# A change to a kernel

A Trainium2 kernel in raw Bass. Each change is traced through the code before it is run; then its result is given, and at the end why.

## The inputs

The reference program's inputs, by name, type and shape:

~~~text
x: float32 [3125, 96]
src: int32 [100000]
dst: int32 [100000]
edge_attr_16: float32 [100000, 16]
L0_gnn_bias1: float32 [96]
L0_gnn_bias2: float32 [96]
L0_gnn_gamma: float32 [96]
L0_gnn_beta: float32 [96]
L1_gnn_W_self1: float32 [96, 96]
L1_gnn_W_neigh1: float32 [96, 96]
L1_gnn_b1: float32 [96]
L1_gnn_W_self2: float32 [96, 96]
L1_gnn_W_neigh2: float32 [96, 96]
L1_gnn_b2: float32 [96]
L2_gnn_W1: float32 [96, 96]
L2_gnn_att_src1: float32 [96]
L2_gnn_att_dst1: float32 [96]
L2_gnn_b1: float32 [96]
L2_gnn_W2: float32 [96, 96]
L2_gnn_att_src2: float32 [96]
L2_gnn_att_dst2: float32 [96]
L2_gnn_b2: float32 [96]
L2_gnn_gn_weight: float32 [96]
L2_gnn_gn_bias: float32 [96]
L2_gnn_gn_mean_scale: float32 [96]
~~~

## The kernel

This version passes the check below. Parts that the changes do not touch are left out, as marked.

~~~python
from collections import namedtuple
from contextlib import ExitStack, contextmanager
import concourse.bass as bass
from concourse import mybir
F32, F16 = mybir.dt.float32, mybir.dt.float16
I32 = mybir.dt.int32
ALU = mybir.AluOpType
ACT = mybir.ActivationFunctionType
AX = mybir.AxisListType.X
P = 128
N = 3125
E = 100000
C = 96
NT = -(-N // P)
NP = NT * P
LAST = N - (NT - 1) * P
G = 5
NG = NT // G
EP, EF = 125, E // 125
EVEN = EP // 16 * 16
SRC_TILE = 0xF80
W = 16
NW = -(-N // W)
WT = 5
WE = WT * P
STEP = 25
NS = EF // STEP
SLICES = 4
LEAD = STEP
KEYS = LEAD + E + WE
CODES = NT * W
HALF = 0.5
RANGES = ((0, 6), (2, 10), (5, 15), (9, 16), (12, 16))
FROM = [lo * NT for lo, hi in RANGES]
WIDE = [(hi - lo) * NT + (hi - lo) * NT % 2 for lo, hi in RANGES]
PIECES = [[(lo * NT, min(hi, seen) * NT), (max(lo, seen) * NT, hi * NT)] if lo < seen < hi else [(lo * NT, hi * NT)]
# ... lines 37 to 48 stand in the diff
UNIT = 0.25
LN_EPS = 1e-5
class Chain:
    def __init__(self, eng, sem):
        self.eng, self.sem, self.n, self.reg, self.per = eng, sem, 0, None, 0
    def value(self):
        return self.n if self.reg is None else self.reg * self.per + self.n
    def __call__(self, ins):
        ins.then_inc(self.sem, 1)
        self.n += 1
        self.eng.wait_ge(self.sem, self.value())
    def lag(self, ins):
        ins.then_inc(self.sem, 1)
        self.n += 1
        self.eng.wait_ge(self.sem, self.value() - 1)
    def later(self, ins):
        ins.then_inc(self.sem, 1)
        self.n += 1
    def all(self):
        self.eng.wait_ge(self.sem, self.value())
    def loop(self, reg, per):
        self.reg, self.per, self.n0 = reg, per, self.n
    def end(self, trips):
        assert self.n - self.n0 == self.per, (self.n, self.n0, self.per)
        self.reg, self.n = None, self.n0 + trips * self.per
def semaphores(nc, k, phase, names):
    held = namedtuple(phase, names)(*[nc.alloc_semaphore(f"{phase}_{n}") for n in names.split()])
    k.held.extend(held)
    return held
@contextmanager
def phases(nc):
    with ExitStack() as c:
        with ExitStack() as inner:
            yield c, inner.enter_context(nc.Block())
def flat(ap):
    return ap.rearrange("p a b -> p (a b)")
def pieces(array):
    return (array[0:EVEN * EF].rearrange("(p f) -> p f", p=EVEN),
            array[EVEN * EF:E].rearrange("(p f) -> p f", p=EP - EVEN))
def load_windows(nc, k, d, eng, engine, load, keys, windows, landed):
    for at in range(0, len(windows), ADDRESSES):
        some = windows[at:at + ADDRESSES]
        _, starts = nc.values_load_multi_w_load_instructions(
            k.start_i[0:1, some[0]:some[-1] + 1], engines=[engine], min_val=0, max_val=STEP * EP * NS,
            skip_runtime_bounds_check_because="a start is STEP times a count of at most EP * NS samples")
        for w, start in zip(some, starts):
            i = w - FIRST[load]
            eng.dma_start(keys[2 * i:2 * i + 2, load % 2, :], d.keys[:, bass.ds(start, WE)]).then_inc(landed, 16)
def build_adjacency(nc, k, d, c):
    def sb(name, shape, dt):
        return c.enter_context(nc.sbuf_tensor(name, shape, dt))
    def sem(name):
        k.held.append(nc.alloc_semaphore(name))
        return k.held[-1]
    k.start_i = sb("start_i", [1, NW], I32)
    window_keys = sb("window_keys", [P, 2, WE], F32)
    unpacked = sb("unpacked", [P, 2, 2, MOST * WT, 2], F16)
    own = sb("own", [P, MOST * WT], F32)
    rows_iota = sb("rows_iota", [P, P], F16)
    codes_iota = sb("codes_iota", [P, CODES + 2], F16)
    bound = sb("bound", [P, NW], F16)
    hot_row = sb("hot_row", [P, 2, QUAD * WT, P], F16)
    hot_code = sb("hot_code", [P, 2, QUAD * sum(WIDE)], F16)
    negative = sb("negative", [P, 2, MOST], F32)
    distance = sb("distance", [P, 2, QUAD, WIDE[-1]], F16)
    node_stats = sb("node_stats", [P, NT, 6], F32)
    part_sum = sb("part_sum", [P, NT], F32)
    zeros = sb("zeros", [P, P], F16)
    sample_i = sb("sample_i", [P, NS], I32)
    sample = sb("sample", [P, NS, 2], F16)
    total = sb("total", [1, 1], F32)
    missed = k.start_i[0:1, 0:1]
    def early(t, dt, n):
        return k.ADJ[0:EP, t, 0:2 * n].bitcast(dt)
    dst, src, row_i, tile_i = (early(t, I32, EF) for t in range(4))
    dst_scaled, row_f, code_f = (early(t, F32, EF) for t in range(4, 7))
    below = [k.ADJ[0:EP, 7 + s, 0:NS // SLICES * NW] for s in range(SLICES)]
    pads = k.ADJ[0:1, 7 + SLICES, 0:4 * (LEAD + WE)].bitcast(F32).rearrange("p (e n) -> p e n", e=2)
    counts = c.enter_context(nc.psum_tensor("counts", [P, 2 * HELD, 512], F32))
    keys_ps = c.enter_context(nc.psum_tensor("keys_ps", [P, 512], F32))
    degree_ps = c.enter_context(nc.psum_tensor("degree_ps", [P, 512], F32))
    count_ps, total_ps = degree_ps[0:1, 0:NW], keys_ps[0:1, 0:NT]
    dst_in, src_in, x_in, keys_out = sem("dst_in"), sem("src_in"), sem("x_in"), sem("keys_out")
    pads_ready, x_pad, iotas, idents = sem("pads_ready"), sem("x_pad"), sem("iotas"), sem("idents")
    scaled_ready, rows_ready, rows_f_ready, codes_ready = (
        sem("scaled_ready"), sem("rows_ready"), sem("rows_f_ready"), sem("codes_ready"))
    below_ready, count_ready, starts_ready = sem("below_ready"), sem("count_ready"), sem("starts_ready")
    window_in = [sem(f"window_in{n}") for n in range(len(LOADS))]
    keys_turned, keys_unpacked = sem("keys_turned"), sem("keys_unpacked")
    hot_ready, counted, stored = sem("hot_ready"), sem("counted"), sem("stored")
    distance_ready, act_hot_ready = sem("distance_ready"), sem("act_hot_ready")
    stats_ready = sem("stats_ready")
    degree_ready, out_deg_ready, total_ready, flag_ready = (
        sem("degree_ready"), sem("out_deg_ready"), sem("total_ready"), sem("flag_ready"))
    clipped, rooted, g_clipped, g_rooted = sem("clipped"), sem("rooted"), sem("g_clipped"), sem("g_rooted")
    dve_chain, pool_chain = sem("dve_chain1"), sem("pool_chain1")
    g_keys_in, g_hot_ready, g_counted, g_window_done, g_stored, g_degree_ready = (
        sem("g_keys_in"), sem("g_hot_ready"), sem("g_counted"), sem("g_window_done"), sem("g_stored"), sem("g_degree_ready"))
    block = c.enter_context(nc.Block())
    at_code = [QUAD * sum(WIDE[:b]) for b in range(WT + 1)]
    key_writes = 16 * 6
    def hot_codes(h, b):
        return hot_code[:, h, at_code[b]:at_code[b + 1]].rearrange("p (w c) -> p w c", w=QUAD)
# ... lines 152 to 160 stand in the diff
    g_row = unpacked[0:EP, :, :, :, :].rearrange("p a b c e -> p (a b c e)")[:, 0:EF]
    g_hot_row = [hot_row[0:EP, 0, b * WT:(b + 1) * WT, :] for b in range(2)]
    g_hot_code = [hot_code[0:EP, b, 0:WT * CODES].rearrange("p (j c) -> p j c", j=WT) for b in range(2)]
    @block.sync
    def _(sp):
        for part, array in zip((dst[0:EVEN, :], dst[EVEN:EP, :]), pieces(d.dst)):
            sp.dma_start(part, array).then_inc(dst_in, 16)
        sp.wait_ge(pads_ready, 3)
        sp.dma_start(d.keys[:, 0:LEAD], pads[:, :, 0:LEAD]).then_inc(keys_out, 16)
        sp.dma_start(d.keys[:, LEAD + E:KEYS], pads[:, :, LEAD:LEAD + WE]).then_inc(keys_out, 16)
        sp.wait_ge(x_pad, 1)
        for g in range(NG):
            full = min((g + 1) * G, NT - 1)
            sp.dma_start(k.X[:, g * G:full, :], d.x[g * G * P:full * P, :].rearrange("(t p) f -> p t f", p=P)).then_inc(x_in, 16)
        sp.dma_start(k.X[0:LAST, NT - 1, :], d.x[(NT - 1) * P:N, :]).then_inc(x_in, 16)
        sp.wait_ge(codes_ready, 1)
        for part, array in zip((code_f[0:EVEN, :], code_f[EVEN:EP, :]), pieces(d.keys[1, LEAD:LEAD + E])):
            sp.dma_start(array, part).then_inc(keys_out, 16)
        sp.wait_ge(keys_out, key_writes)
        sp.wait_ge(starts_ready, 1)
        for load in range(len(LOADS)):
            if load >= 2:
# ... lines 183 to 189 stand in the diff
        with sp.If(again):
            sp.dma_start(g_row_f, d.keys[0, LEAD:LEAD + E].rearrange("(p f) -> p f", p=EP)).then_inc(g_keys_in, 16)
            sp.dma_start(g_code, d.keys[1, LEAD:LEAD + E].rearrange("(p f) -> p f", p=EP)).then_inc(g_keys_in, 16)
            sp.wait_ge(g_keys_in, 32)
    @block.gpsimd
    def _(pool):
        chain = Chain(pool, pool_chain)
        pool.iota(bound[:, :], pattern=[[1, NW]], base=0, channel_multiplier=0,
                  allow_small_or_imprecise_dtypes=True).then_inc(iotas, 1)
        chain(pool.memset(k.ident[:, :], 0.0))
        pool.affine_select(out=k.ident[:, :], in_=k.ident[:, :], compare_op=ALU.not_equal, fill=1.0,
                           base=0, pattern=[[-1, P]], channel_multiplier=1).then_inc(idents, 1)
        pool.iota(own[:, :], pattern=[[CODES // 2 * QUAD, MOST // QUAD], [0, WT], [CODES // 2, QUAD]], base=0,
                  channel_multiplier=0, allow_small_or_imprecise_dtypes=True).then_inc(iotas, 1)
        pool.iota(rows_iota[:, :], pattern=[[1, P]], base=0, channel_multiplier=0,
                  allow_small_or_imprecise_dtypes=True).then_inc(iotas, 1)
        chain(pool.iota(codes_iota[:, :], pattern=[[1, CODES + 2]], base=0, channel_multiplier=0,
                        allow_small_or_imprecise_dtypes=True))
        pool.tensor_scalar(codes_iota[:, :], codes_iota[:, :], HALF, None, ALU.mult).then_inc(iotas, 1)
        pool.wait_ge(idents, 1)
        pool.tensor_copy(k.ident_h[:, :], k.ident[:, :]).then_inc(idents, 1)
        pool.tensor_scalar(k.loops_h[:, :], k.ident[:, :], UNIT, None, ALU.mult)
        pool.memset(zeros[:, :], 0.0).then_inc(idents, 1)
    @block.vector
    def _(dve):
        chain = Chain(dve, dve_chain)
        dve.memset(pads[:, 0, :], -1.0).then_inc(pads_ready, 1)
        dve.memset(pads[:, 1, 0:LEAD], -1.0).then_inc(pads_ready, 1)
        dve.memset(pads[:, 1, LEAD:], HALF * NT * (N + P)).then_inc(pads_ready, 1)
        dve.memset(k.X[:, NT - 1, :], 0.0).then_inc(x_pad, 1)
        chain(dve.memset(k.ones_h[:, :], 1.0))
        chain(dve.memset(k.ones[:, :], 1.0))
        dve.memset(k.ADJ[:, :, NW * W:NP], 0.0)
        dve.wait_ge(dst_in, 32)
        chain(dve.tensor_scalar(sample_i[0:EP, :], dst.rearrange("p (s j) -> p s j", j=STEP)[:, :, 0], 4, None,
                                ALU.logical_shift_right))
        chain(dve.tensor_copy(sample[0:EP, :, :], sample_i[0:EP, :].unsqueeze(2).to_broadcast([EP, NS, 2])))
        dve.wait_ge(src_in, 32)
        dve.tensor_scalar(row_i, src, P - 1, None, ALU.bitwise_and).then_inc(rows_ready, 1)
        chain(dve.tensor_scalar(tile_i, src, SRC_TILE, None, ALU.bitwise_and))
        dve.wait_ge(scaled_ready, 1)
        nc.vector.scalar_tensor_tensor(out=code_f, in0=tile_i, scalar=HALF / P, in1=dst_scaled, op0=ALU.mult,
                                       op1=ALU.add).then_inc(codes_ready, 1)
        dve.wait_ge(iotas, 1)
        n = NS // SLICES
        for s in range(SLICES):
            dve.tensor_tensor(below[s].rearrange("p (s a b) -> p s a b", s=n, b=2),
                              bound[0:EP, :].rearrange("p (a b) -> p a b", b=2).unsqueeze(1).to_broadcast([EP, n, NW // 2, 2]),
                              sample[0:EP, s * n:(s + 1) * n, :].unsqueeze(2).to_broadcast([EP, n, NW // 2, 2]),
                              ALU.is_gt).then_inc(below_ready, 1)
        dve.wait_ge(x_in, 16 * (NG + 1))
        for t in range(NT):
            if t == STATS_FIRST:
                dve.wait_ge(count_ready, 1)
                dve.tensor_scalar(k.start_i[:, :], count_ps, float(STEP), None, ALU.mult).then_inc(starts_ready, 1)
            last = dve.bn_stats(node_stats[:, t, :], k.X[:, t, :])
        last.then_inc(stats_ready, 1)
        dve.wait_ge(iotas, 4)
        def unpack(load):
            n = LOADS[load] * WT
            keys = keys_ps[:, 0:2 * n].rearrange("p (n e) -> p n e", e=2)
            dve.wait_ge(keys_turned, load + 1)
            chain.later(dve.tensor_copy(unpacked[:, load % 2, 0, 0:n, :], keys[:, :, 0:1].to_broadcast([P, n, 2])))
            chain(nc.vector.scalar_tensor_tensor(out=unpacked[:, load % 2, 1, 0:n, :], in0=keys[:, :, 1:2].to_broadcast([P, n, 2]),
                                                 scalar=HALF * CODES * FIRST[load],
# ... lines 255 to 257 left out
            dve.tensor_scalar(negative[:, load % 2, 0:LOADS[load]].rearrange("p (g w) -> p g w", w=QUAD), last,
                              -1.0, None, ALU.mult).then_inc(keys_unpacked, 1)
        def hot(load, q):
            h, first = q % 2, (q - quads(load)[0]) * QUAD * WT
# ... lines 262 to 276 left out
        for load in range(len(LOADS)):
            for q in quads(load):
                hot(load, q)
                if q == unpack_after(load) and load + 1 < len(LOADS):
# ... lines 281 to 323 left out
                                          ALU.is_equal)
                        chain.all()
                        for j in range(WT):
                            last = dve.tensor_scalar(g_hot_code[b][:, j, :], codes_iota[0:EP, 0:CODES],
                                                     g_code[:, bass.ds(r * 2 * WT + (b * WT + j), 1)], None, ALU.is_equal)
                        last.then_inc(g_hot_ready, 1)
            chain.end(NW)
            dve.wait_ge(g_degree_ready, 1)
            degrees()
            chain(dve.tensor_scalar(k.out_deg[:, :], k.out_deg[:, :], 1 / UNIT, None, ALU.mult))
            products_of_norms(g_clipped)
            dve.wait_ge(g_rooted, 1)
            chain(dve.reciprocal(k.roots[:, :, :], k.roots[:, :, :]))
    @block.tensor
    def _(pe):
        n = NS // SLICES
        def keep_busy(times):
            for _ in range(times):
                nc.tensor.matmul(keys_ps[:, 0:NW], bound[:, 0:P], bound[:, :], start=True, stop=True)
        pe.wait_ge(iotas, 1)
        keep_busy(BUSY_FIRST)
        for s in range(SLICES):
            pe.wait_ge(below_ready, s + 1)
            for i in range(n):
                last = nc.tensor.matmul(count_ps, k.ones_h[0:EP, 0:1], below[s][:, i * NW:(i + 1) * NW],
                                        start=s == 0 and i == 0, stop=s == SLICES - 1 and i == n - 1)
        last.then_inc(count_ready, 1)
        keep_busy(BUSY_NEXT)
        pe.wait_ge(idents, 3)
        def turn(load):
            rows = 2 * LOADS[load]
            pe.wait_ge(window_in[load], 16 * LOADS[load])
            if load > 0:
                pe.wait_ge(keys_unpacked, load)
            out = keys_ps[:, 0:WT * rows].rearrange("p (g b e) -> p g b e", b=WT, e=2 * QUAD)
            for b in range(WT):
                last = nc.tensor.transpose(out[:, :, b, :], window_keys[0:rows, load % 2, b * P:(b + 1) * P], k.ident[0:rows, 0:rows])
            last.then_inc(keys_turned, 1)
        def pair(q, half):
            p = 2 * q + half
            if p >= HELD:
                pe.wait_ge(stored, p - HELD + 1)
            for b in range(WT):
                if b < WT - 1:
                    pe.wait_ge(hot_ready, WT * q + 2 + b)
                else:
                    pe.wait_ge(act_hot_ready, q + 1)
                for i in range(2):
                    w = 2 * half + i
                    for start, end in PIECES[b]:
                        last = nc.tensor.matmul(counts[:, 2 * (p % HELD) + i, start:end], hot_row[:, q % 2, b * QUAD + w, :],
                                                hot_codes(q % 2, b)[:, w, start - FROM[b]:end - FROM[b]],
                                                start=b == 0, stop=b == WT - 1)
            last.then_inc(counted, 1)
        def degree(p):
            pe.wait_ge(stored, p + 1)
            for i in range(2):
                at = (2 * p + i) * W
                last = nc.tensor.matmul(degree_ps[:, 0:CODES], k.ident_h[:, :], k.ADJ[:, :, at:at + W],
# ... lines 383 to 395 stand in the diff
        last.then_inc(degree_ready, 1)
        pe.wait_ge(out_deg_ready, 1)
        nc.tensor.matmul(total_ps, k.ones[:, 0:1], k.out_deg[:, :], start=True, stop=True).then_inc(total_ready, 1)
        pe.wait_ge(flag_ready, 1)
        again = pe.value_load(missed, min_val=0, max_val=1)
        with pe.If(again):
            def clear(out, stop=False):
                return nc.tensor.matmul(out, zeros[:, :], codes_iota[:, 0:CODES], start=not stop, stop=stop)
            clear(degree_ps[:, 0:CODES])
            with pe.Fori(0, NW) as w:
                pe.wait_ge(g_stored, w + 1)
                clear(counts[:, 0, 0:CODES])
                with pe.Fori(0, batches // 2) as r:
                    for b in range(2):
                        pe.wait_ge(g_hot_ready, w * batches + r * 2 + (b + 1))
                        for j in range(WT):
                            last = nc.tensor.matmul(counts[:, 0, 0:CODES], g_hot_row[b][:, j, :], g_hot_code[b][:, j, :],
                                                    start=False, stop=False)
                        last.then_inc(g_counted, 1)
                clear(counts[:, 0, 0:CODES], stop=True).then_inc(g_window_done, 1)
                pe.wait_ge(g_stored, w + 2)
                nc.tensor.matmul(degree_ps[:, 0:CODES], k.ident_h[:, :], k.ADJ[:, :, bass.ds(w * W, W)], start=False,
                                 stop=False)
            clear(degree_ps[:, 0:CODES], stop=True).then_inc(g_degree_ready, 1)
    @block.scalar
    def _(act):
        for part, array in zip((src[0:EVEN, :], src[EVEN:EP, :]), pieces(d.src)):
            act.dma_start(part, array).then_inc(src_in, 16)
        act.preload_act_table(ACT.Copy)
        act.wait_ge(dst_in, 32)
        nc.scalar.activation(dst_scaled, dst, ACT.Copy, scale=HALF * NT).then_inc(scaled_ready, 1)
        act.wait_ge(rows_ready, 1)
        nc.scalar.activation(row_f, row_i, ACT.Copy).then_inc(rows_f_ready, 1)
        act.wait_ge(rows_f_ready, 1)
        for part, array in zip((row_f[0:EVEN, :], row_f[EVEN:EP, :]), pieces(d.keys[0, LEAD:LEAD + E])):
# ... lines 431 to 439 stand in the diff
            act.wait_ge(keys_unpacked, load + 1)
            if q >= 2:
                act.wait_ge(act_hot_ready, q - 1)
            for w in range(QUAD):
                at = (q - quads(load)[0]) * QUAD + w
                nc.scalar.activation(distance[:, q % 2, w, :], codes_iota[:, FROM[-1]:CODES], ACT.Abs,
                                     bias=negative[:, load % 2, at:at + 1]).then_inc(distance_ready, 1)
        def one_hot(q):
            act.wait_ge(distance_ready, QUAD * (q + 1))
            if q >= 2:
                act.wait_ge(counted, 2 * (q - 1))
            nc.scalar.activation(hot_codes(q % 2, WT - 1), distance[:, q % 2, :, :], ACT.Relu, scale=-1 / HALF,
                                 bias=1.0).then_inc(act_hot_ready, 1)
        of = [load for load in range(len(LOADS)) for q in quads(load)]
# ... lines 454 to 459 stand in the diff
            if p % 2 == 1 and p // 2 + 1 < len(of):
                one_hot(p // 2 + 1)
            act.wait_ge(counted, p + 1)
            nc.scalar.activation(k.ADJ[:, :, 2 * p * W:2 * (p + 1) * W].rearrange("p t (b o) -> p t b o", o=W),
                                 counts_of(2 * (p % HELD), 2), ACT.Copy, scale=UNIT).then_inc(stored, 1)
        act.preload_act_table(ACT.Sqrt)
        act.wait_ge(clipped, 1)
        nc.scalar.activation(k.roots[:, :, :], k.clipped[:, :, :], ACT.Sqrt).then_inc(rooted, 1)
        act.wait_ge(stored, PAIRS)
        act.wait_ge(flag_ready, 1)
        again = act.value_load(missed, min_val=0, max_val=1)
        with act.If(again):
            act.sem_inc(g_stored, 1)
            with act.Fori(0, NW) as w:
                act.wait_ge(g_window_done, w + 1)
                nc.scalar.activation(k.ADJ[:, :, bass.ds(w * W, W)].unsqueeze(2),
                                     counts_of(0, 1), ACT.Copy, scale=UNIT).then_inc(g_stored, 1)
            act.wait_ge(g_stored, NW + 1)
            act.wait_ge(g_clipped, 1)
            nc.scalar.activation(k.roots[:, :, :], k.clipped[:, :, :], ACT.Sqrt).then_inc(g_rooted, 1)
PARTS = 2
SCALE = 2048.0
ONE = PARTS * C
YC = ONE + 2
CHUNK = 4
CW = CHUNK * P
BC = C + 1
BIG = 3.0e38
BN_EPS = GN_EPS = 1e-5
def tiles(ap, g, n=G):
    return ap[:, g * n:(g + 1) * n, :] if isinstance(g, int) else ap[:, bass.ds(g * n, n), :]
def group(ap, g):
    return ap[:, g * G:(g + 1) * G]
def across(ap):
    return ap.unsqueeze(2).to_broadcast([P, ap.shape[1], C])
def down(ap, n=NT):
    return ap.unsqueeze(1).to_broadcast([P, n, C])
def part(y, q, g):
    return tiles(y, g)[:, :, q * C:(q + 1) * C]
def pe_aggregate(k, nc, pe, s, y, y_ready, reads, cols, after, drained=None, between=None):
    def product(j, i):
        return nc.tensor.matmul(k.ps[:, j % G, 0:cols], k.ADJ[:, i, j * P:(j + 1) * P], y[:, i, 0:cols],
                                start=i == 0, stop=i == NT - 1)
    for g in range(NG):
        pe.wait_ge(y_ready, g + 1)
        for j in range(G):
            if g == 0 and drained is not None:
                pe.wait_ge(drained, NT - G + j + 1)
            for i in range(g * G, (g + 1) * G):
                last = product(j, i)
            if g == NG - 1:
                last.then_inc(s.summed, 1)
        if between is not None:
            between(g)
    for j in range(NT):
        if j >= G:
            pe.wait_ge(s.emptied, (j + 1 - G) * reads)
            for i in range(NT):
                last = product(j, i)
# ... lines 519 to 580 left out
def convolutions(nc, k, d, c, block):
# ... lines 582 to 706 left out
        for n, (first, end) in enumerate(zip((0, *FINISHED), FINISHED)):
# ... lines 708 to 734 left out
    def _(pe):
        def turn(j):
            for at, first, end in BN_TURN_AT:
                if j == at:
                    if end > CHUNK * 3:
                        pe.wait_ge(s.emptied, 2 * (NT - G + (end - CHUNK * 3) // CHUNK))
                    pe.wait_ge(s.h_ready, end)
                    turn_tiles(nc, k, pe, s.tiles_turned, first, end)
        pe_aggregate(k, nc, pe, s, k.Y, s.y_ready, 2, ONE + 1, turn)
# ... lines 744 to 762 left out
def sage(nc, k, d, c, block):
# ... lines 764 to 883 left out
    def _(pe):
        def turn(j, v):
            pe.wait_ge(v.agg_ready, j + 1)
            if j >= 1:
                pe.wait_ge(v.copied, j)
            nc.tensor.transpose(k.ps[0:C, TURNED, 0:P], A[:, j % 3, :], k.ident[:, :])
            nc.tensor.transpose(k.ps[0:C, TURNED, P:2 * P], k.H[:, j, :], k.ident[:, :]).then_inc(v.turned, 1)
# ... lines 891 to 897 left out
        def step(v, w):
            def after(j):
# ... lines 900 to 903 left out
                if 1 <= j <= NT:
                    turn(j - 1, v)
# ... lines 906 to 919 left out
def prepare_attention(nc, k, d, c, block, name, layer):
# ... lines 921 to 946 left out
        for ch in range(2):
# ... lines 948 to 1047 left out
                normalised(g, HT[g], ACT.Identity, k.scale, k.shift).then_inc(s.copied, 1)
            act.preload_act_table(ACT.Exp)
        for g in range(NG):
            if first:
                act.wait_ge(s.turned, g + 1)
                if g >= 2:
                    act.wait_ge(s.product, g - 1)
                nc.scalar.activation(HT[g % 2], turned_banks(g), ACT.Copy).then_inc(s.copied, 1)
            elif g == 1:
                act.wait_ge(s.product, 1)
                normalised(NG - 1, HT[0], ACT.Identity, k.scale, k.shift).then_inc(s.copied, 1)
            if g >= 1:
                factor(g - 1)
                empty(g - 1)
            if g >= 2:
                high(g - 2)
        factor(NG - 1)
        empty(NG - 1)
        act.wait_ge(s.ad_turned, 1)
        nc.scalar.activation(HT[0][0:NT, 0:P], k.ps[0:NT, 2, 0:P], ACT.Copy).then_inc(s.ad_copied, 1)
        nc.scalar.activation(k.in_norm[:, :], k.a_d[:, :], ACT.Exp, scale=1 - SLOPE).then_inc(s.exp_ready, 1)
        high(NG - 2)
        high(NG - 1)
    @block.tensor
    def _(pe):
        def turn(g):
            pe.wait_ge(k.h_ready, G * (g + 1))
            if g >= 2:
                pe.wait_ge(s.copied, g - 1)
            for t in range(G):
                last = nc.tensor.transpose(turned_banks(g)[:, t * P:(t + 1) * P], k.H[:, g * G + t, :], k.ident[:, :])
            last.then_inc(s.turned, 1)
        def multiply(g):
            pe.wait_ge(s.copied if first else s.leaked, g + 1)
            if g >= 2:
                pe.wait_ge(s.emptied_d, g - 1)
                pe.wait_ge(s.emptied_a, g - 1)
            for t in range(G):
                last = nc.tensor.matmul(k.ps[:, 4 + g % 2, t * (C + 2):(t + 1) * (C + 2)], HT[g % len(HT)][:, t * P:(t + 1) * P],
                                        weights, start=True, stop=True)
            last.then_inc(s.product, 1)
        for g in range(NG + 1):
            if g < NG and first:
                turn(g)
            if g >= 1:
                multiply(g - 1)
        pe.wait_ge(s.emptied_d, NG)
        nc.tensor.transpose(k.ps[0:NT, 2, 0:P], k.a_d[:, :], k.ident[:, :]).then_inc(s.ad_turned, 1)
        pe.wait_ge(s.extremes, 1)
        nc.tensor.transpose(k.ps[0:4, 6, 0:P], ext[:, 0:4], k.ident[:, :]).then_inc(s.ex_turned, 1)
        pe.wait_ge(s.ex_diag, 1)
        nc.tensor.matmul(k.ps[:, 7, 0:4], k.ones[0:4, :], ext[0:4, 5:9], start=True, stop=True).then_inc(s.ex_rows, 1)
SLOPE = 0.2
NC = NT // CHUNK
SHIFT_STEPS, ROUND = 5, 6
CHUNKS, STRIDE = 8, 3
ACC, TURN, ROWS_U, ROWS_V, OUT, OTHER_OUT = 0, 1, 2, 3, 6, 0
EXPS = (4, 5, 7)
SMALL = 6.0
LARGEST, SMALLEST = 16.0, 0.25
# ... lines 1108 to 1121 stand in the diff
    for g in range(NG):
        sp.dma_start(tiles(k.R, g), tiles(d.residual, g)).then_inc(k.r_back, 16)
    for g in range(NG):
        sp.dma_start(tiles(k.X, g), tiles(d.kept_x, g)).then_inc(k.x_back, 16)
def turn_chunk(k, d, sp, m, first=0, end=NG):
    for a in range(first, end):
        sp.dma_start(k.ADJ[:, a * G:(a + 1) * G, m * G * P:(m + 1) * G * P],
                     d.kept_adj[a * G * P:(a + 1) * G * P, m * G * P:(m + 1) * G * P], transpose=True).then_inc(k.adj_turned[m], 16)
def attend(nc, k, d, name, b, last=False, passed=()):
    with ExitStack() as c:
        t = semaphores(nc, k, name, "chain exact_max over_ready under_ready used bank_done first_out both_out z_ready sum_ready "
                       "h_written row_0 row_1 exact_larger step_ready vectors tiles_turned measured")
        exact_names = "chain max_ready max_turned uv_ready diag_ready rows_ready exp_ready prob_ready used out_copied out_turned small h_written larger"
        s = namedtuple(name + "_exact", exact_names)(*t[0:len(exact_names.split())])
        own = c.enter_context(nc.sbuf_tensor(f"{name}_masks", [P, OWN * SLOT], F32))
        prob, odd, out_sb = (k.loose[:, n * CW:(n + m) * CW] for n, m in ((0, 2), (2, 1), (3, 1)))
        prob = prob.rearrange("p (a q) -> p a q", a=2)
        exp_v = k.x_memory[:, 0:3 * CW].rearrange("p (a q) -> p a q", a=3)
        vectors = c.enter_context(nc.sbuf_tensor(f"{name}_vectors", [P, 3 * CHUNK + G], F32))
        peak, u, v = (vectors[:, n * CHUNK:(n + 1) * CHUNK] for n in range(3))
        rz = vectors[:, 3 * CHUNK:]
        block = c.enter_context(nc.Block())
        diag = k.spare[:, 0:2 * CW].rearrange("p (a q) -> p a q", a=2)
        def cols(ch, n):
            return bass.ds(ch * (STRIDE * P), n * P)
        def nodes(ch, n):
            return bass.ds(ch * STRIDE, n)
        def exact_vector(dve):
            chain = Chain(dve, s.chain)
            def maxima(ch, n):
                acc = (k.ps[:, ACC, 0:n * P], odd[:, 0:n * P])
                dve.wait_ge(s.larger, ch * NT + 1)
                for e in range(2):
                    dve.tensor_scalar(acc[e], k.ADJ[:, e, cols(ch, n)], k.a_unit[:, e:e + 1], None, ALU.min).then_inc(s.larger, 1)
                def step(i, e):
                    dve.wait_ge(s.larger, ch * NT + i)
                    nc.vector.scalar_tensor_tensor(out=acc[e], in0=k.ADJ[:, bass.ds(i, 1), cols(ch, n)].rearrange("p a q -> p (a q)"),
                                                   scalar=k.a_unit[:, bass.ds(i, 1)], in1=acc[e], op0=ALU.min,
                                                   op1=ALU.max).then_inc(s.larger, 1)
                with dve.Fori(0, (NT - 3) // 2) as r:
                    for e in range(2):
                        step(r * 2 + (2 + e), e)
                step(NT - 1, 0)
                dve.wait_ge(s.larger, ch * NT + (NT + 1))
                dve.tensor_tensor(acc[1], acc[0], acc[1], ALU.max).then_inc(s.max_ready, 1)
            def shifts(ch, n):
                dve.wait_ge(s.max_turned, ch + 1)
                ad, pk, uu, vv = k.a_d[:, nodes(ch, n)], peak[:, 0:n], u[:, 0:n], v[:, 0:n]
                chain(dve.tensor_reduce(pk, k.ps[:, TURN, 0:n * P].rearrange("p (b q) -> p b q", q=P), axis=AX, op=ALU.max))
                chain(dve.tensor_scalar(pk, pk, k.unscale[:, 0:1], k.unscale[:, 1:2], ALU.mult, ALU.add))
                chain(dve.tensor_tensor(pk, pk, ad, ALU.add))
                chain(nc.vector.scalar_tensor_tensor(out=pk, in0=pk, scalar=SLOPE, in1=pk, op0=ALU.mult, op1=ALU.max))
                chain(dve.tensor_tensor(uu, ad, pk, ALU.subtract))
                nc.vector.scalar_tensor_tensor(out=vv, in0=ad, scalar=SLOPE, in1=pk, op0=ALU.mult,
                                               op1=ALU.subtract).then_inc(s.uv_ready, 1)
            def larger(ch, i, e, n):
                dve.wait_ge(s.exp_ready, ch * NT + (i + 1))
                bank = k.ps[:, EXPS[e], 0:n * P]
                dve.tensor_tensor(bank, bank, exp_v[:, e, 0:n * P], ALU.max).then_inc(s.small, 1)
            def probability(ch, i, e, n):
# ... lines 1182 to 1287 left out
        for ch in range(NG):
# ... lines 1289 to 1335 left out
        def small_vector(dve):
# ... lines 1337 to 1361 left out
            for u, (ch, first, n) in enumerate(units):
                drains = [q for q in range(G) if ch and first <= DRAINED[q] < first + n]
# ... lines 1364 to 1370 left out
                    under(u)
                if ch and first <= DRAINED[G - 1] + 1 < first + n:
                    write(ch - 1)
                for at in MEASURE_AT:
                    if ch == NG - 1 and first <= at < first + n:
                        measure(nc, k, dve, t.tiles_turned, t.measured, MEASURE_AT.index(at))
            measure(nc, k, dve, t.tiles_turned, t.measured, MEASURED_EARLY)
            for q in range(G):
                add(NG - 1, q)
            write(NG - 1)
            for n in range(MEASURED_EARLY + 1, NC + 1):
                measure(nc, k, dve, t.tiles_turned, t.measured, n)
            dve.wait_ge(t.h_written, NG)
        def step(act, x):
            ch, i = divmod(x, NT)
            if i == 0:
                act.wait_ge(k.row_ready[ch] if ch < 2 else (t.row_0, t.row_1)[ch % 2], 16 * max(ch // 2, 1))
            u = unit_at[x]
            if over_slots[u][1] and x == end_of(u) - units[u][2]:
                act.wait_ge(t.used, over_slots[u][1])
            nc.scalar.activation(step_of(x), row[ch % 2], ACT.Relu, bias=k.a_s5[:, i:i + 1], scale=STEEP).then_inc(t.step_ready, 1)
        def small_scalar(act):
            def first_out(ch, q):
                j = ch * G + q
                if ch and q == 0:
                    act.wait_ge(t.h_written, ch)
                if q < G - 1:
                    act.wait_ge(t.bank_done, ch * (G - 1) + q + 1)
                else:
                    act.wait_ge(t.used, (ch + 1) * NT)
                nc.scalar.activation(parts[:, q, :], bank_of(j)[:, 0:2 * BC], ACT.Copy, scale=k.in_norm[:, j:j + 1]).then_inc(t.first_out, 1)
            for x in range(steps):
                ch, i = divmod(x, NT)
                if x >= UNBRANCHED:
                    step(act, x)
                for q in range(G):
                    if ch and DRAINED[q] == i:
                        first_out(ch - 1, q)
            for q in range(G):
                first_out(NG - 1, q)
        def small_tensor(pe):
            def product(ch, i, q):
                j = ch * G + q
                x = ch * NT + i
                bank = bank_of(j)
                nc.tensor.matmul(bank[:, 0:2 * BC], mask_of(over_slots, x)[:, q * P:(q + 1) * P], features[0][:, i, :], start=i == 0, stop=False)
                return nc.tensor.matmul(bank[:, 2 * BC:4 * BC], mask_of(under_slots, x)[:, q * P:(q + 1) * P], features[1][:, i, :], start=False,
                                        stop=i == NT - 1)
            def use(ch, i, blocks):
                u = unit_at[ch * NT + i]
                pe.wait_ge(t.over_ready, u + 1)
                pe.wait_ge(t.under_ready, u + 1)
                for q in blocks:
                    j = ch * G + q
                    if i == 0 and j >= BANKS:
                        pe.wait_ge(t.both_out, j + 1 - BANKS)
                    end = product(ch, i, q)
                    if q == G - 1:
                        end.then_inc(t.used, 1)
# ... lines 1430 to 1448 stand in the diff
            pe.wait_ge(t.h_written, NG)
            turn_tiles(nc, k, pe, t.tiles_turned, (NC - 1) * CHUNK, NT)
        @block.sync
        def _(sp):
            for to, of in zip((k.mscale, k.gat_bias, k.norm_weight, k.norm_beta), (d.gn_mean_scale, b, d.gn_weight, d.gn_bias)):
                sp.dma_start(to, of.rearrange("(f a) -> f a", a=1)).then_inc(t.vectors, 16)
            wide = sp.value_load(k.wide[0:1, 0:1], min_val=0, max_val=1)
            with sp.If(wide):
                if last:
                    sp.wait_ge(s.h_written, CHUNKS)
                    load_back(k, d, sp)
                    for m in range(NG - 1):
                        turn_chunk(k, d, sp, m, 0, NG if m < NG - 2 else HELD_BACK)
            with sp.Else():
                small_sync(sp)
            sp.wait_ge(t.vectors, 4 * 16)
        @block.vector
        def _(dve):
            wide = dve.value_load(k.wide[0:1, 0:1], min_val=0, max_val=1)
            with dve.If(wide):
                dve.wait_ge(t.step_ready, UNBRANCHED)
                exact_vector(dve)
            with dve.Else():
                small_vector(dve)
        @block.gpsimd
        def _(pool):
            if passed:
                nc.clear_and_free_semaphores(passed)
            wide = pool.value_load(k.wide[0:1, 0:1], min_val=0, max_val=1)
            with pool.If(wide):
                pool.wait_ge(t.step_ready, UNBRANCHED)
                exact_gpsimd(pool)
        @block.scalar
        def _(act):
            for x in range(UNBRANCHED):
                step(act, x)
            wide = act.value_load(k.wide[0:1, 0:1], min_val=0, max_val=1)
            with act.If(wide):
                exact_scalar(act)
            with act.Else():
                small_scalar(act)
        @block.tensor
        def _(pe):
            wide = pe.value_load(k.wide[0:1, 0:1], min_val=0, max_val=1)
            with pe.If(wide):
                exact_tensor(pe)
            with pe.Else():
                small_tensor(pe)
def graph_norm(nc, k, d, c, block, name):
    s = semaphores(nc, k, name, "chain var_h dev_h affine")
    mean, var, offset, unit, scale, shift, dev, less = (k.columns[:, n:n + 1] for n in range(4, 12))
    k.affine, k.scale, k.shift = s.affine, scale, shift
    @block.vector
    def _(dve):
        chain = Chain(dve, s.chain)
        chain.later(dve.bn_aggr(k.columns[:, 4:6], k.column_stats.rearrange("p n e -> p (n e)")))
        chain.later(dve.tensor_scalar(unit, k.mscale, -1.0, None, ALU.mult))
        chain(dve.tensor_scalar(less, k.mscale, -1.0, 1.0, ALU.mult, ALU.add))
        chain(dve.tensor_tensor(less, less, k.gat_bias, ALU.mult))
        chain.later(nc.vector.scalar_tensor_tensor(out=offset, in0=mean, scalar=unit, in1=less, op0=ALU.mult, op1=ALU.add))
# ... lines 1509 to 1676 left out
        for first, end in zip((0, *ENDS), ENDS):
# ... lines 1678 to 1776 left out
~~~

## The check

Each version is built for the chip and then run in the instruction-level simulator with its race detector on. The run must end, and the outputs must be finite and agree with the reference within bounds. A version can fail by a data race, a semaphore race, a deadlock, NaN or inf, wrong values, a read of memory that it has not written, or a refusal by the build. The simulator fills memory that was never written with NaN and refuses most reads of bytes that still belong to an earlier tile.

## Change 1, to the kernel above

~~~diff
--- before.py
+++ after.py
@@ -37,12 +37,12 @@
           for (lo, hi), seen in zip(RANGES, (0, 6, 10, 15, 16))]
 QUAD = 4
 ADDRESSES = 12
-LOADS = (8, 16, 28, 36, 36, 36, 36)
+LOADS = (4, 8, 16, 24, 36, 36, 36, 36)
 FIRST = [sum(LOADS[:n]) for n in range(len(LOADS) + 1)]
 MOST = max(LOADS)
 PAIRS = NW // 2
 HELD = 3
-BY_ACT = 4
+BY_ACT = (2, 4, 3)
 LATER = 2
 STATS_FIRST = 5
 BUSY_FIRST, BUSY_NEXT = 60, 45
@@ -152,9 +152,9 @@
     def quads(load):
         return range(FIRST[load] // QUAD, FIRST[load + 1] // QUAD)
     def turn_after(load):
-        return quads(load)[0] if load == 0 else quads(load)[-3]
+        return quads(load)[0] if load == 1 else quads(load)[-3]
     def unpack_after(load):
-        return quads(load)[-1] if load == 0 else quads(load)[-2]
+        return quads(load)[-1] if load < 2 else quads(load)[-2]
     batches = EF // WT
     g_code = window_keys[0:EP, :, :].rearrange("p a b -> p (a b)")[:, 0:EF]
     g_row_f = hot_row[0:EP, 1, :, :].rearrange("p a b -> p (a b)")[:, 0:2 * EF].bitcast(F32)
@@ -183,7 +183,7 @@
                 sp.wait_ge(keys_turned, load - 1)
             windows = range(FIRST[load], FIRST[load + 1])
             load_windows(nc, k, d, sp, mybir.EngineType.SP, load, window_keys,
-                         windows[:len(windows) - BY_ACT] if load < 2 else windows, window_in[load])
+                         windows[:len(windows) - BY_ACT[load]] if load < len(BY_ACT) else windows, window_in[load])
         sp.wait_ge(x_in, 16 * (NG + 1))
         sp.wait_ge(flag_ready, 1)
         again = sp.value_load(missed, min_val=0, max_val=1)
@@ -383,13 +383,14 @@
                                         start=p == 0 and i == 0, stop=p == PAIRS - 1 and i == 1)
             return last
         turn(0)
+        turn(1)
         for load in range(len(LOADS)):
             for q in quads(load):
                 for half in range(2):
                     pair(q, half)
                     if 2 * q + half >= LATER:
                         degree(2 * q + half - LATER)
-                if q == turn_after(load) and load + 1 < len(LOADS):
+                if load and q == turn_after(load) and load + 1 < len(LOADS):
                     turn(load + 1)
         for p in range(PAIRS - LATER, PAIRS):
             last = degree(p)
@@ -431,9 +432,13 @@
             act.dma_start(array, part).then_inc(keys_out, 16)
         act.wait_ge(keys_out, key_writes)
         act.wait_ge(starts_ready, 1)
-        for load in range(2):
+        def load_some(load):
+            if load >= 2:
+                act.wait_ge(keys_turned, load - 1)
             load_windows(nc, k, d, act, mybir.EngineType.Activation, load, window_keys,
-                         range(FIRST[load + 1] - BY_ACT, FIRST[load + 1]), window_in[load])
+                         range(FIRST[load + 1] - BY_ACT[load], FIRST[load + 1]), window_in[load])
+        load_some(0)
+        load_some(1)
         def counts_of(window, n):
             return counts[:, window:window + n, 0:CODES].rearrange("p b (o t) -> p t b o", t=NT)
         def distances(load, q):
@@ -454,6 +459,7 @@
         act.wait_ge(iotas, 4)
         distances(0, 0)
         one_hot(0)
+        load_some(2)
         for p in range(PAIRS):
             if p % 2 == 0 and p // 2 + 1 < len(of):
                 distances(of[p // 2 + 1], p // 2 + 1)
@@ -1108,14 +1114,15 @@
 FEATURE_SCALE = 8.0
 STEEP = 1e30
 BANKS, FIRST_BANK = 8, 4
-AHEAD = 3
+AHEAD, BEHIND, BEHIND_LAST = 4, 4, 3
+EARLY, LATE = (0, 1, 2), (0, 1)
 OWN, UNBRANCHED = 7, 2
 MOST_TILES = 2
 SINGLES = (3, 1, 1, 1, 1)
 MASK = G * P // 2
 SLOT = MOST_TILES * MASK
 DMA_SCRATCH = 1024
-DRAINED = (2, 2, 4, 6, 8)
+DRAINED = (4, 5, 7, 8, 9)
 TURN_FROM, MEASURE_AT, MEASURED_EARLY = 10, (18, 22), 2
 HELD_BACK = 4
 def load_back(k, d, sp):
@@ -1430,19 +1437,19 @@
                     elif i == NT - 1:
                         end.then_inc(t.bank_done, 1)
             for ch in range(NG):
-                for q in range(G):
+                for blocks in (EARLY, range(len(EARLY), G)):
                     for i in range(AHEAD):
-                        use(ch, i, [q])
-                end = NT if ch < NG - 1 else NT - AHEAD
+                        use(ch, i, blocks)
+                end = NT - (BEHIND if ch < NG - 1 else BEHIND_LAST)
                 for i in range(AHEAD, end):
                     use(ch, i, range(G))
                     if ch == NG - 1 and i >= TURN_FROM:
                         if i == TURN_FROM:
                             pe.wait_ge(t.h_written, NG - 1)
                         turn_tiles(nc, k, pe, t.tiles_turned, i - TURN_FROM, i - TURN_FROM + 1)
-                for q in range(G):
+                for blocks in (LATE, range(len(LATE), G)) if ch < NG - 1 else [[q] for q in range(G)]:
                     for i in range(end, NT):
-                        use(ch, i, [q])
+                        use(ch, i, blocks)
             for n in range(NC // 2, NC - 1):
                 pe.wait_ge(t.both_out, (NG - 1) * G + n - NC // 2 + 1)
                 turn_tiles(nc, k, pe, t.tiles_turned, n * CHUNK, (n + 1) * CHUNK)
~~~

### Trace

1. The diff, hunk by hunk.
- LOADS becomes eight loads (4, 8, 16, 24, 36×4). FIRST, `quads`, the number of `window_in` semaphores and BY_ACT (2, 4, 3) follow.
- `turn_after` and `unpack_after` change the trips that refill `keys_ps`, `unpacked` and `negative`.
- SP's share of `window_keys` uses BY_ACT[load] for loads 0 to 2.
- PE issues `turn(1)` up front and skips the turn test for load 0.
- ACT gets `load_some`, with a `keys_turned` wait for load 2, called after `one_hot(0)`.
- Attention: AHEAD 4, BEHIND 4/3, EARLY, LATE and DRAINED (4,5,7,8,9) reorder PE's bank accumulation, mask slot holding and drains.

2. Counts. NW = 196. 4+8+16+24+144 = 196, and FIRST = 0, 4, 12, 28, 52, 88, 124, 160, 196, all multiples of QUAD. The quads are 0; 1–2; 3–6; 7–12; 13–21; and so on. MOST stays 36, so no buffer grows. One more semaphore is allocated; the full total is unseen, but the growth is one.

3. Does `turn_after(0)` index out of range? quads(0) has one entry, so `[-3]` would raise. The call reads `if load and q == turn_after(load)`, and `and` stops at load 0. Load 1 gives quad 1, load 2 quad 4, load 3 quad 10. Loads 2 and up have at least 4 quads.

4. Do the window counts match? Load 0: SP has windows 0–1, ACT 2–3, giving 64 = 16·4. Load 1: SP 4–7, ACT 8–11, giving 128. Load 2: SP 12–24 (13 windows, batches of 12 and 1), ACT 25–27, giving 256. Load 3 is all SP, two batches of 12. Every window is issued once and `16 * LOADS[load]` is met exactly. The batch of one is a new size for the register load; its slice `some[0]:some[-1] + 1` has one element, a legal shape.

5. Window buffer reuse. Load 2 writes parity 0, last read by `turn(0)`. ACT waits `keys_turned >= 1` and so does SP, on the increment attached to the last transpose of `turn(0)`. PE matmuls complete in program order per the Trainium skill's TensorE page, so that increment covers all five transposes. Load 3 waits for 2 on SP. The two engines write disjoint rows.

6. Does `turn(1)` ahead of pair 0 close a cycle? It waits for window_in[1], issued by SP and ACT before any `keys_turned` wait, and for `keys_unpacked >= 1`. unpack(0) needs only `keys_turned >= 1`, from `turn(0)`. The line calling unpack(0) is left out, but it must precede hot(0,0), which reads its result. DVE then runs hot(0,0) and unpack(1), which needs `keys_turned >= 2`. ACT does distances(0,0) on `keys_unpacked >= 1`, one_hot(0), then load_some(2), whose wait is already met. There is no cycle.

7. Later trips. `turn(2)` comes after quad 1 (pairs 2, 3) and needs `keys_unpacked >= 2`, from unpack(1). At p = 4 ACT calls distances(2,3), needing `keys_unpacked >= 3`; unpack(2) follows hot(1,2) and needs `keys_turned >= 3`. PE reaches `turn(2)` after pair 3 and degree(1), which need at most `stored` 2, and ACT has stored 0–3 by then. At p = 12, distances(3,7) needs unpack(3), after hot(2,5) and `turn(3)`, which follows quad 4; pairs 8 and 9 are long served. With loads 4 and up the distances keep the former form.

8. Could DVE overwrite `negative` parity 0 in unpack(2) while ACT still reads it for quad 0? unpack(2) waits `keys_turned >= 3`, PE posts that after pair(0), and pair(0) waited `act_hot_ready` 1, which follows the distances of quad 0. For unpack(3), `turn(3)` lies behind quad 4, so load 1's quads 1–2 are finished. `keys_ps` is refilled only after `keys_unpacked`, as `turn` states.

9. Shapes of load 0: rows = 8, `keys_ps[:, 0:40]` splits into g = 1, b = 5, e = 8. The transpose output is [128, 1, 8] from [8, 128]. `negative[..., 0:4]` splits into g = 1, w = 4. These are legal.

10. Attention, PE order. Chapter 0: blocks 0, 1, 2 for i = 0..3, then 3, 4 for i = 0..3, all five for i = 4..20, then 0, 1 for 21..24, then 2, 3, 4 for 21..24. Each block sees i in rising order with start at i = 0, each block has its own bank, and `used` (block 4) rises in step order. `bank_done` rises in order 0, 1, 2, 3, which matches ACT's `ch * (G - 1) + q + 1`. The last chapter ends at 22 as before, so turn_tiles still covers i = 10..21.

11. Drains against banks. Block j waits `both_out >= j + 1 - 8`. In chapter 2, blocks 0–2 wait 3, 4, 5, all chapter 0 outputs drained in chapter 1. Blocks 3 and 4 wait 6 and 7, chapter 1's blocks 0 and 1, which ACT now drains after steps 4 and 5 of chapter 2. Nothing of chapter 2 is `used` at that point. So ACT must write steps 0..5 and DVE must reach those units with no slot release from this chapter.

12. Are there enough slots? With SINGLES (3,1,1,1,1) and two tiles per unit, chapter 2 has units 0, (1,2), (3,4), (5,6): four over slots, and three or four under slots. Chapter 0 has units 0, 1, 2, (3,4): EARLY needs all four over and under before `used` moves. The tail 21..24 needs two units. The lines that build `over_slots` and `under_slots` are left out. OWN = 7 alone would give four and three, which would deadlock, but the name OWN beside shared memory such as `k.loose` and `k.x_memory` suggests borrowed slots besides. This stays open and is not a shown fault.

13. Write and turn. Step 10, `DRAINED[G - 1] + 1`, lies in unit (9,10) for chapters past 0, the unit that also drains block 4 at step 9. The printed order puts `write(ch - 1)` after `under(u)`; the add itself is in left-out lines. ACT's first_out after step 9 precedes step 10, so no circle arises. PE waits h_written 4 at i = 10 only after using step 10, whose masks are ready before the write.

14. Weighing. The adjacency part closes on printed lines. The riskiest new access there is unpack(2) over `negative`, closed by `dve.wait_ge(keys_turned, load + 1)` through PE's order. The one serious exposure is a deadlock over mask slots, if fewer than four exist per kind. No printed line shows that shortage, so a pass is the likelier forecast.

Verdict before the run: it passes the check (chance of passing: 69 in 100).

### Result

The version passed the check. It also gave the right result on a Trainium2 chip.

## Why change 1 passed

A near version deadlocked:

~~~text
DeadlockException: Deadlock detected!
simulate(): machine quiescent with 40 timeline(s) still parked — deadlock:
  core 0 I-10579: parked on SemWait { wait: SyncWait { sync_type: semaphore, id: 116, ant_name: Some("gat1_tiles_turned"), wait_mode: sem_ge_imm, wait_value: Some(3), wait_reg: None }, receive_overhead_ns: 7 }
  core 0 I-12836: parked on SemWait { wait: SyncWait { sync_type: semaphore, id: 107, ant_name: Some("gat1_both_out"), wait_mode: sem_ge_imm, wait_value: Some(21), wait_reg: None }, receive_overhead_ns: 29 }
[cut]
~~~

From that version to this one:

~~~diff
--- before.py
+++ after.py
@@ -1115,5 +1115,5 @@
 STEEP = 1e30
 BANKS, FIRST_BANK = 8, 4
-AHEAD, BEHIND = 4, 4
+AHEAD, BEHIND, BEHIND_LAST = 4, 4, 3
 EARLY, LATE = (0, 1, 2), (0, 1)
 OWN, UNBRANCHED = 7, 2
@@ -1441,5 +1441,5 @@
                     for i in range(AHEAD):
                         use(ch, i, blocks)
-                end = NT - BEHIND
+                end = NT - (BEHIND if ch < NG - 1 else BEHIND_LAST)
                 for i in range(AHEAD, end):
                     use(ch, i, range(G))
~~~

The place that the near version got wrong is the last attention chapter, where PE turns tiles 0 and up inside `for i in range(AHEAD, end)`. With `NT` 25 and `BEHIND_LAST` 3, `end` is 22, so i runs to 21 and `turn_tiles(..., i - TURN_FROM, i - TURN_FROM + 1)` covers tiles 0 to 11: three whole chunks of four. The next turns, n = 3 and 4, begin at tile 12 and first wait `both_out` for 20 + 1 = 21.

The near version had `end = NT - BEHIND` = 21 in every chapter. i stopped at 20, tiles stopped at 10, and tile 11 was turned nowhere. DVE calls `measure` for `MEASURED_EARLY` = 2, the third chunk, before `add(NG - 1, q)`. The message shows both ends: a wait for `gat1_tiles_turned` 3 and one for `gat1_both_out` 21. Likely the first is DVE in that `measure` and the second PE before n = 3; the bodies of `turn_tiles`, `measure` and `add` are not printed. DVE would owe the 21st `both_out`, PE the third chunk.

The rule comes from the code: the in-loop turns must finish every chunk measured before the last adds. The kernel before the change used `NT - AHEAD` with `AHEAD` 3, also 22.

The trace in hindsight. Step 10 decided it: it recounts that the last chapter ends at 22 and that turns cover i = 10..21. It did not follow what a lost tile 11 would do, a cycle between `tiles_turned` 3 and `both_out` 21. Step 14 is too narrow in "The one serious exposure": this turn count was another tight place, closed here by step 10, and the one that broke the near version. Step 14 is false in "The adjacency part closes on printed lines": the calls of `unpack` and most of the body of `hot` are left out, as step 6 itself says of unpack(0). Step 12 rested on left-out slot lists, and step 6 on the unseen call of unpack(0). The pass, in the simulator and on the chip, settles that the mask slots suffice for this order; their number remains unprinted.

To carry over. When a change moves the end of a loop that also does side work per trip, recount that side work (here tiles turned per chunk) against the next range's start and against every wait that stands before the following release.
